# A change to a kernel

A Trainium2 kernel in raw Bass. Each change is traced through the code before it is run; then its result is given, and at the end why.

## The inputs

From the reference program:

~~~python
kernel_name = 'mk_xattn_ffn_d2_seqx_r8_58e187'
~~~

The reference program's inputs, by name, type and shape:

~~~text
x: float32 [32, 64, 256]
ctx_1024: float32 [32, 64, 128]
L0_xattn_Wq: float32 [256, 256]
L0_xattn_bq: float32 [256]
L0_xattn_Wk: float32 [128, 256]
L0_xattn_bk: float32 [256]
L0_xattn_Wv: float32 [128, 256]
L0_xattn_bv: float32 [256]
L0_xattn_Wkv_dca: float32 [128, 512]
L0_xattn_bkv_dca: float32 [512]
L0_xattn_qn_w: float32 [16]
L0_xattn_qn_b: float32 [16]
L0_xattn_kn_w: float32 [16]
L0_xattn_kn_b: float32 [16]
L0_xattn_kn_dca_w: float32 [16]
L0_xattn_kn_dca_b: float32 [16]
L0_xattn_Wo: float32 [256, 256]
L0_xattn_bo: float32 [256]
L0_ffn_gate_w: float32 [256, 768]
L0_ffn_up_w: float32 [256, 768]
L0_ffn_down_w: float32 [768, 256]
L0_ffn_gate_scale: float32 [768]
L0_ffn_up_scale: float32 [768]
L0_ffn_down_scale: float32 [256]
L1_xattn_Wq: float32 [256, 2048]
L1_xattn_Wk: float32 [128, 2048]
L1_xattn_Wv: float32 [128, 2048]
L1_xattn_Wo: float32 [2048, 256]
L1_xattn_gq: float32 [128]
L1_xattn_gk: float32 [128]
L1_ffn_w_gating: float32 [2, 256, 1024]
L1_ffn_w_linear: float32 [1024, 256]
~~~

## The kernel

This version passes the check below. Parts that the changes do not touch are left out, as marked.

~~~python
from contextlib import ExitStack
import numpy as np
import concourse.bass as bass
from concourse import mybir
F32 = mybir.dt.float32
F32R = mybir.dt.float32r
BF16 = mybir.dt.bfloat16
U32 = mybir.dt.uint32
U16 = mybir.dt.uint16
ALU = mybir.AluOpType
ACT = mybir.ActivationFunctionType
AX = mybir.AxisListType
P = 128
B, S, D, CD = 32, 64, 256, 128
ROWS = B * S
NT = ROWS // P
KD = D // P
PER = P // S
H = 16
# ... lines 20 to 33 left out
DH = 128
RMS_EPS = 1e-5
SCALE1 = DH ** -0.5
HC = 4
NC = H // HC
# ... lines 39 to 43 left out
W_CHUNK = 256
W0_CHUNKS = W0_COLS // W_CHUNK
NU = NT * NC
# ... lines 47 to 49 left out
def after(eng, sem, count):
    if isinstance(count, int) and count <= 0:
        return
    eng.wait_ge(sem, count)
# ... lines 54 to 70 left out
        for tp in range(2):
# ... lines 72 to 85 left out
def live(i, n):
    return not isinstance(i, int) or 0 <= i < n
def build(nc, A, out):
# ... lines 89 to 94 left out
    with root:
        def sb(stack, name, shape, dt=F32):
            return stack.enter_context(nc.sbuf_tensor(name, shape, dt))
        def sem(name):
            return root.enter_context(nc.semaphore(name))
        bank = [root.enter_context(nc.psum_tensor(f"bank{k}", [P, 512], F32)) for k in range(8)]
        x_sb = sb(root, "x_sb", [P, NT, D])
        ident = sb(root, "ident", [P, P])
        ones_col = sb(root, "ones_col", [P, 1])
        three_half = sb(root, "three_half", [P, 1])
        row_stats = sb(root, "row_stats", [P, NT, 2])
        row_bn = sb(root, "row_bn", [P, NT, 6])
# ... lines 107 to 124 left out
        w1_k = [w[:, KD * H * DH:W1_COLS] for w in (w1_hi, w1_lo)]
# ... lines 126 to 130 left out
        m_lo = sb(root, "m_lo", [P, H, D], F32R)
# ... lines 132 to 147 left out
        a_cT_hi = sb(sa, "a_cT_hi", [P, 2, 2, PER, 2, S], F32R)
        a_cT_lo = sb(sa, "a_cT_lo", [P, 2, 2, PER, 2, S], F32R)
# ... lines 150 to 158 left out
        v_blk = sb(sa, "v_blk", [P, 2, PER, KD, 4 * VSTEP])
        prob = sb(sa, "prob", [P, 2, H, S])
# ... lines 161 to 179 left out
        m_hi = sb(sm, "m_hi", [P, H, D], F32R)
        sv = ExitStack()
        wv_raw = sb(sv, "wv_raw", [P, H, DH])
        wo_raw = sb(sv, "wo_raw", [P, H, D])
        wvT = sb(sv, "wvT", [P, HC, CD])
        sv.close()
        sc = ExitStack()
        c_ctx = sb(sc, "c_ctx", [P, 2, CD])
        c_dup = sb(sc, "c_dup", [P, 2, PER, CD])
        c_dup_hi = sb(sc, "c_dup_hi", [P, 2, PER, CD], F32R)
        c_dup_lo = sb(sc, "c_dup_lo", [P, 2, PER, CD], F32R)
# ... lines 191 to 204 stand in the diff
        psums = sb(sc, "psums", [P, HC])
        pinv = sb(sc, "pinv", [P, 2, HC])
        pT_hi = sb(sc, "pT_hi", [P, HC // 2, P], F32R)
        pT_lo = sb(sc, "pT_lo", [P, HC // 2, P], F32R)
        z_hi = sb(sc, "z_hi", [P, HC, P], F32R)
        z_lo = sb(sc, "z_lo", [P, HC, P], F32R)
        sc.close()
# ... lines 212 to 248 left out
        row_steps = sem("row_steps")
# ... lines 250 to 258 left out
        wvo_in, g_in = sem("wvo_in"), sem("g_in")
        wvT_done, wvT_ready, m_done, m_hi_ready, m_lo_ready = sem("wvT_done"), sem("wvT_ready"), sem("m_done"), sem("m_hi_ready"), sem("m_lo_ready")
        c_ctx_in = [sem("c_ctx_in0"), sem("c_ctx_in1")]
        c_dup_in = [sem("c_dup_in0"), sem("c_dup_in1")]
        g_ready, sums_set = sem("g_ready"), sem("sums_set")
        c_xhat_ready, cxT_done, cxT_hi, cxT_lo = sem("c_xhat_ready"), sem("cxT_done"), sem("cxT_hi"), sem("cxT_lo")
        cT_done, cT_hi, cT_lo, dup_ready = sem("cT_done"), sem("cT_hi"), sem("cT_lo"), sem("dup_ready")
# ... lines 266 to 271 stand in the diff
            sem(n) for n in ("pmax_ready", "p_shifted", "p_scaled", "p_exp", "psum_ready", "pinv_ready", "p_ready")]
        pT_done, pT_hi_ready, pT_lo_ready = sem("pT_done"), sem("pT_hi_ready"), sem("pT_lo_ready")
        z_done, z_hi_ready, z_lo_ready, out_done, c_updated = [
            sem(n) for n in ("z_done", "z_hi_ready", "z_lo_ready", "out_done", "c_updated")]
        d_rounded, d_xhat_ready, dT_done, dT_ready = sem("d_rounded"), sem("d_xhat_ready"), sem("dT_done"), sem("dT_ready")
        d_gate_done, d_up_done, d_down_done = sem("d_gate_done"), sem("d_up_done"), sem("d_down_done")
        gate_b_ready, gelu_ready, up_b_ready, hid_b_ready, hid8_ready = [
            sem(n) for n in ("gate_b_ready", "gelu_ready", "up_b_ready", "hid_b_ready", "hid8_ready")]
# ... lines 280 to 285 stand in the diff
        LN_N = 4 + GUESS_N
        BIAS_DMAS = 4 + PER * (4 + 2 + 4)
        RS_N = NT + GUESS_N + NEWT_N
        def clip_u(n):
            return min(n, NU) if isinstance(n, int) else n
        def clip(n):
            return min(n, NT) if isinstance(n, int) else n
        def newton_steps(eng, done, base, y, half, tmp):
            for n in range(0, NEWT_N, 4):
                if n:
                    eng.wait_ge(done, base + n)
                eng.tensor_tensor(tmp, y, y, ALU.mult).then_inc(done, 1)
                eng.wait_ge(done, base + n + 1)
                eng.tensor_tensor(tmp, tmp, half, ALU.mult).then_inc(done, 1)
                eng.wait_ge(done, base + n + 2)
                eng.tensor_tensor(tmp, three_half[:, :].to_broadcast(tmp.shape), tmp, ALU.subtract).then_inc(done, 1)
                eng.wait_ge(done, base + n + 3)
                eng.tensor_tensor(y, y, tmp, ALU.mult).then_inc(done, 1)
        def first_guess(eng, done, base, half, var_sum, scale, eps, y):
            eng.tensor_scalar(half, var_sum, scale * 0.5, eps * 0.5, ALU.mult, ALU.add).then_inc(done, 1)
            eng.tensor_scalar(y, var_sum, scale, eps, ALU.mult, ALU.add).then_inc(done, 1)
            eng.wait_ge(done, base + 2)
            eng.tensor_scalar(y.bitcast(U32), y.bitcast(U32), 1, None, ALU.logical_shift_right).then_inc(done, 1)
            eng.wait_ge(done, base + 3)
            eng.tensor_scalar(y.bitcast(U32), y.bitcast(U32), -1.0, RSQRT_MAGIC, ALU.mult, ALU.add).then_inc(done, 1)
        def e4m3_magic(eng, done, base, w, magic, power=None):
# ... lines 312 to 317 left out
            eng.tensor_scalar(magic, power, E4M3_LEAST, 1.5 * 2.0 ** 20, ALU.max, ALU.mult).then_inc(done, 1)
        def row_rstd_all(dve, phase):
            base = phase * RS_N
            dve.wait_ge(row_steps, NT * (phase + 1))
            for t in range(NT):
                dve.bn_aggr(row_stats[:, t, :], row_bn[:, t, :]).then_inc(rs, 1)
            base += NT
            dve.wait_ge(rs, base)
            first_guess(dve, rs, base, row_u[:, :], row_stats[:, :, 1], 1.0, LN_EPS, row_rstd[:, :, 0])
            dve.wait_ge(rs, base + GUESS_N)
            newton_steps(dve, rs, base + GUESS_N, row_rstd[:, :, 0], row_u[:, :], row_v[:, :])
            dve.wait_ge(rs, base + GUESS_N + NEWT_N)
        @block.sync
        def _(sp):
            sp.dma_start(x_sb[:, :, :], x_dram).then_inc(x_in, 16)
# ... lines 333 to 347 left out
            for b in range(PER):
# ... lines 349 to 402 left out
            for g in range(NG):
                rows = slice(GT * g, GT * (g + 1))
                sp.wait_ge(d_updated, GT * (g + 1))
                sp.dma_start(out_dram[:, rows, :], x_sb[:, rows, :]).then_inc(stored, 16)
            sp.wait_ge(stored, NG * 16)
        @block.gpsimd
        def _(pool):
            pool.memset(ident[:, :], 0.0).then_inc(consts, 1)
            pool.memset(ones_col[:, :], 1.0).then_inc(consts, 1)
            pool.memset(three_half[:, :], 1.5).then_inc(consts, 1)
            pool.wait_ge(consts, 3)
            pool.affine_select(out=ident[:, :], in_=ident[:, :], compare_op=ALU.not_equal, fill=1.0,
# ... lines 415 to 422 left out
            def step(i, k):
                t, par, nxt = i - 2, k % 2, (k + 1) % 2
                if live(t, NT):
                    pool.wait_ge(inv_ready, t + 1)
                    pool.tensor_tensor(prob[:, par, :, 0:MAIN], prob[:, par, :, 0:MAIN],
                                       sinv[:, par, 0, :].unsqueeze(2).to_broadcast([P, H, MAIN]), ALU.mult).then_inc(prob_ready, 1)
                    pool.tensor_tensor(prob[:, par, :, MAIN:S], prob[:, par, :, MAIN:S],
                                       sinv[:, par, 1, :].unsqueeze(2).to_broadcast([P, H, DCA]), ALU.mult).then_inc(prob_ready, 1)
                t = i
                if live(t, NT):
                    pool.wait_ge(xhat_ready, t + 1)
                    pool.tensor_tensor(x_sb[:, t, :], x_sb[:, t, :], bo_bc[:, :], ALU.add).then_inc(x_biased, 1)
                    pool.wait_ge(ln_steps, LN_N * t + LN_N)
                    base = NEWT_N * t
                    newton_steps(pool, newton, base, qk_rstd[:, :], qk_half[:, :], qk_tmp[:, :])
                    pool.wait_ge(scaled, t + 1)
                    after(pool, t_done, t - 1)
                    for s in range(2):
                        heads = qk_norm[:, s * H:(s + 1) * H, :]
                        pool.tensor_tensor(heads, heads, ln_w[:, s, :].unsqueeze(1).to_broadcast([P, H, HD0]),
                                           ALU.mult).then_inc(affine, 1)
                    for s in range(2):
                        pool.wait_ge(affine, AFF_N * t + 1 + s)
                        pool.tensor_tensor(
                            qk_pad[:, par, s, :, :, 0:HD0].rearrange("p c g d -> p g c d"),
                            qk_norm[:, s * H:(s + 1) * H, :].rearrange("p (g c) d -> p g c d", g=GRP),
                            ln_b[:, s, :].unsqueeze(1).unsqueeze(1).to_broadcast([P, GRP, NCH, HD0]),
                            ALU.add).then_inc(affine, 1)
                c = i + 1
                if live(c, W0_CHUNKS):
                    pool.wait_ge(magic_steps, 2 * c + 2)
                    cols = bass.ds(c * W_CHUNK, W_CHUNK)
                    magic = rnd[:, nxt, :]
                    pool.tensor_tensor(w0_raw[:, cols], w0_raw[:, cols], magic, ALU.add).then_inc(w0_steps, 1)
                    pool.wait_ge(w0_steps, 2 * c + 1)
                    pool.tensor_tensor(w0[:, cols], w0_raw[:, cols], magic, ALU.subtract).then_inc(w0_steps, 1)
            run_steps(pool, A_FIRST, A_LOOP0, A_LOOP1, A_LAST, 2, step)
            def step(g, j, par):
                u = J0 * g + j
                cols = bass.ds(u * W_CHUNK, W_CHUNK)
                pool.wait_ge(w2_magic, 2 * (u + 1))
                pool.tensor_tensor(w2_raw[:, cols], w2_raw[:, cols], rnd[:, par, :], ALU.add).then_inc(w2_added, 1)
                pool.wait_ge(hid_hi_ready, u + 1)
                pool.tensor_tensor(hid_lo[:, par, :], hid[:, par, :], hid_hi[:, par, :].bitcast(F32), ALU.subtract).then_inc(hid_lo_ready, 1)
# ... lines 467 to 485 stand in the diff
            run_units(pool, step, tile)
            def rounded(t, k):
                pool.wait_ge(d_magic, 2 * (t + 1))
                pool.tensor_tensor(d_xhat[:, k, :], d_xhat[:, k, :], d_rnd[:, k, :], ALU.add).then_inc(d_rounded, 1)
                pool.wait_ge(d_rounded, t + 1)
                pool.tensor_tensor(d_xhat[:, k, :], d_xhat[:, k, :], d_rnd[:, k, :], ALU.subtract).then_inc(d_xhat_ready, 1)
            for t in range(GT):
                rounded(t, t % 2)
            def hidden8(u, par):
                pool.wait_ge(hid_added, u + 1)
                after(pool, d_down_done, u - 1)
                pool.tensor_tensor(hid8[:, par, :], hid_r[:, par, :], h_rnd[:, par, :], ALU.subtract).then_inc(hid8_ready, 1)
# ... lines 498 to 506 left out
        def _(dve):
            dve.wait_ge(w_hi_ready, 3)
            main = wraw[:, 0:2 * D].rearrange("p (h two d) -> p two h d", two=2, d=HD0)
            dve.tensor_tensor(wkv_lo[:, :, 0, :].rearrange("p s (h d) -> p s h d", d=HD0), main,
                              wkv_hi[:, :, 0, :].bitcast(F32).rearrange("p s (h d) -> p s h d", d=HD0), ALU.subtract).then_inc(w_lo_ready, 1)
            dve.tensor_tensor(wkv_lo[:, :, 1, :], wraw[:, 2 * D:4 * D].rearrange("p (s n) -> p s n", s=2),
                              wkv_hi[:, :, 1, :].bitcast(F32), ALU.subtract).then_inc(w_lo_ready, 1)
            dve.tensor_tensor(wq_lo[:, :, :], wraw[:, 4 * D:6 * D].rearrange("p (k n) -> p k n", k=KD),
                              wq_hi[:, :, :].bitcast(F32), ALU.subtract).then_inc(w_lo_ready, 1)
            dve.wait_ge(consts, 4)
            dve.wait_ge(x_in, 16)
            for t in range(NT):
                dve.bn_stats(row_bn[:, t, :], x_sb[:, t, :]).then_inc(row_steps, 1)
# ... lines 520 to 522 left out
            def step(i, k):
# ... lines 524 to 526 left out
                if live(t, NT):
                    after(dve, xT_done, t - 1)
                    dve.tensor_scalar(a_xhat[:, nxt, :], x_sb[:, t, :], row_stats[:, t, 0:1], row_rstd[:, t, :],
                                      ALU.subtract, ALU.mult).then_inc(xhat_ready, 1)
                t = i
                if live(t, NT):
# ... lines 533 to 536 left out
                    dve.tensor_tensor(flat, bank[1][:, :], bqk[:, :, :].rearrange("p s n -> p (s n)"), ALU.add).then_inc(ln_steps, 1)
                    dve.wait_ge(ln_steps, base + 1)
                    dve.tensor_reduce(qk_mean[:, :], qk_cent[:, :, :], AX.X, ALU.add).then_inc(ln_steps, 1)
                    dve.wait_ge(ln_steps, base + 2)
                    dve.tensor_scalar(qk_mean[:, :], qk_mean[:, :], 1.0 / HD0, None, ALU.mult).then_inc(ln_steps, 1)
                    dve.wait_ge(ln_steps, base + 3)
                    dve.tensor_tensor(qk_cent[:, :, :], qk_cent[:, :, :],
                                      qk_mean[:, :].unsqueeze(2).to_broadcast([P, 2 * H, HD0]), ALU.subtract).then_inc(cent_ready, 1)
                t = i - 2
                if live(t, NT):
                    dve.wait_ge(exp_ready, 2 * t + 2)
                    dve.tensor_reduce(ssum[:, 0, :], prob[:, par, :, 0:MAIN], AX.X, ALU.add).then_inc(sum_ready, 1)
                    dve.tensor_reduce(ssum[:, 1, :], prob[:, par, :, MAIN:S], AX.X, ALU.add).then_inc(sum_ready, 1)
# ... lines 550 to 560 left out
                if live(t, NT):
                    dve.wait_ge(s_group, GRP * (t + 1))
                    for c in range(2):
                        half = bank[5 + c][:, :].rearrange("p (h s) -> p h s", s=S)
                        hh = slice(c * H // 2, (c + 1) * H // 2)
# ... lines 566 to 574 left out
                if live(t, NT):
                    dve.wait_ge(max_ready, 4 * (t + 1))
                    after(dve, pt_done, t - 1)
                    for c in range(2):
                        half = bank[5 + c][:, :].rearrange("p (h s) -> p h s", s=S)
                        hh = slice(c * H // 2, (c + 1) * H // 2)
# ... lines 581 to 592 left out
                if live(t, NT):
# ... lines 594 to 597 left out
                    for seg, (lo, hi) in enumerate(((0, MAIN), (MAIN, S))):
                        for cp in range(2):
                            keys = bank[0][:, D:D + P].rearrange("p (b s) -> p b s", b=PER)[:, :, lo:hi]
# ... lines 601 to 626 left out
            def transposed_lo(t, k):
                dve.wait_ge(fT_hi, t + 1)
                cols = bass.ds(t * P, P)
# ... lines 630 to 634 left out
            def step(g, j, par):
# ... lines 636 to 640 left out
                if j < J0:
# ... lines 642 to 644 left out
                    dve.scalar_tensor_tensor(hid[:, par, :], bank[2 + par][:, :], up_sc[:, j:j + 1], silu[:, par, :],
                                             ALU.mult, ALU.mult).then_inc(hid_ready, 1)
                if more:
                    transposed_lo(t, j % 2)
                cols = bass.ds(u * W_CHUNK, W_CHUNK)
                dve.wait_ge(w1_hi_ready, u + 1)
                dve.tensor_tensor(w1_lo[:, cols], w1_raw[:, cols], w1_hi[:, cols].bitcast(F32), ALU.subtract).then_inc(w1_lo_ready, 1)
                after(dve, w2_ready, u - 1)
                e4m3_magic(dve, w2_magic, 2 * u, w2_raw[:, cols], rnd[:, par, :])
# ... lines 654 to 657 left out
            def round_w2(u, par):
                cols = bass.ds(u * W_CHUNK, W_CHUNK)
                dve.wait_ge(w2_added, u + 1)
                dve.tensor_tensor(w2[:, cols], w2_raw[:, cols], rnd[:, par, :], ALU.subtract).then_inc(w2_ready, 1)
            def group_output(g):
                for b in range(2):
# ... lines 664 to 667 left out
                    rows = x_sb[:, bass.ds(GT * g + 2 * b, 2), :]
                    dve.tensor_tensor(y_tmp[:, :, :], two, down_sc[:, :].unsqueeze(1).to_broadcast([P, 2, D]), ALU.mult).then_inc(f_scaled, 1)
                    dve.wait_ge(f_scaled, 2 * g + b + 1)
                    dve.tensor_tensor(rows, y_tmp[:, :, :], rows, ALU.add).then_inc(f_updated, 2)
                    dve.wait_ge(f_updated, GT * g + 2 * b + 2)
                    for r in range(2):
                        dve.bn_stats(row_bn[:, GT * g + 2 * b + r, :], x_sb[:, GT * g + 2 * b + r, :]).then_inc(row_steps, 1)
# ... lines 675 to 677 left out
            for n in range(H // 2):
                dve.wait_ge(m_hi_ready, n + 1)
                dve.tensor_tensor(m_lo[:, 2 * n:2 * n + 2, :].rearrange("p h n -> p (h n)"), bank[1 + n % 2][:, :],
                                  m_hi[:, 2 * n:2 * n + 2, :].bitcast(F32).rearrange("p h n -> p (h n)"), ALU.subtract).then_inc(m_lo_ready, 1)
            dve.wait_ge(m_lo_ready, H // 2)
            dve.memset(sums[:, :, :], 1.0).then_inc(sums_set, 1)
            dve.wait_ge(sums_set, 1)
            dve.wait_ge(g_in, 2 * 16)
            dve.tensor_tensor(gk_q[:, :], gq_gk[:, 0:1], gq_gk[:, 1:2], ALU.mult).then_inc(g_ready, 1)
            row_rstd_all(dve, 2)
            def xhat(t, k):
                after(dve, cxT_done, t - 1)
                dve.tensor_scalar(c_xhat[:, k, :], x_sb[:, t, :], row_stats[:, t, 0:1], row_rstd[:, t, :],
                                  ALU.subtract, ALU.mult).then_inc(c_xhat_ready, 1)
            def xhat_lo(t, k):
                dve.wait_ge(cxT_hi, t + 1)
                cols = bass.ds(t * P, P)
                dve.tensor_tensor(xT_lo[:, :, cols], bank[6 + k][:, 0:D].rearrange("p (k n) -> p k n", k=KD),
                                  xT_hi[:, :, cols].bitcast(F32), ALU.subtract).then_inc(cxT_lo, 1)
            def all_xhat(t, k):
                if live(t, NT):
                    xhat(t, k)
                if live(t - 1, NT):
                    xhat_lo(t - 1, 1 - k)
            run_steps(dve, 0, 2, NT, NT + 1, 2, all_xhat)
            def ctx_lo(t, tp):
                dve.wait_ge(cT_hi, t + 1)
                dve.tensor_tensor(c_cT_lo[:, tp, :], bank[4][:, D:D + P], c_cT_hi[:, tp, :].bitcast(F32), ALU.subtract).then_inc(cT_lo, 1)
# ... lines 706 to 767 stand in the diff
                dve.tensor_scalar(d_xhat[:, k, :], x_sb[:, t, :], row_stats[:, t, 0:1], row_rstd[:, t, :],
                                  ALU.subtract, ALU.mult).then_inc(d_normed, 1)
                dve.wait_ge(d_normed, t + 1)
                e4m3_magic(dve, d_magic, 2 * t, d_xhat[:, k, :], d_rnd[:, k, :])
            for t in range(GT):
                transposed8(t, t % 2)
            def step(g, j, par):
                u = J1 * g + j
# ... lines 776 to 783 left out
            def hidden8(u, par):
                dve.wait_ge(up_b_ready, u + 1)
                dve.wait_ge(gelu_ready, u + 1)
                dve.tensor_tensor(hid_b[:, par, :], gelu_b[:, par, :], up_b[:, par, :], ALU.mult).then_inc(hid_b_ready, 1)
# ... lines 788 to 791 left out
                dve.tensor_tensor(hid_r[:, par, :], hid_b[:, par, :], h_rnd[:, par, :], ALU.add).then_inc(hid_added, 1)
            def group_output8(g):
                for b in range(2):
# ... lines 795 to 798 left out
                    rows = x_sb[:, bass.ds(GT * g + 2 * b, 2), :]
                    dve.tensor_copy(y_b[:, :, :], two).then_inc(d_rounded_y, 1)
                    dve.wait_ge(d_rounded_y, 2 * g + b + 1)
                    dve.tensor_tensor(rows, y_b[:, :, :], rows, ALU.add).then_inc(d_updated, 2)
# ... lines 803 to 806 left out
        def _(act):
            act.wait_ge(w_in, 5 * 16)
            main = wraw[:, 0:2 * D].rearrange("p (h two d) -> p two h d", two=2, d=HD0)
            act.activation(wkv_hi[:, :, 0, :].rearrange("p s (h d) -> p s h d", d=HD0), main, ACT.Copy).then_inc(w_hi_ready, 1)
            act.activation(wkv_hi[:, :, 1, :], wraw[:, 2 * D:4 * D].rearrange("p (s n) -> p s n", s=2), ACT.Copy).then_inc(w_hi_ready, 1)
            act.activation(wq_hi[:, :, :], wraw[:, 4 * D:6 * D].rearrange("p (k n) -> p k n", k=KD), ACT.Copy).then_inc(w_hi_ready, 1)
            act.wait_ge(zeros, 4)
            def step(i, k):
                par, nxt = k % 2, (k + 1) % 2
                t = i
                if live(t, NT):
                    act.wait_ge(cent_ready, t + 1)
                    after(act, ln_steps, LN_N * (t - 1) + 4)
                    act.activation(qk_sq[:, :, :], qk_cent[:, :, :], ACT.Square).then_inc(sq_ready, 1)
                t = i - 1
                if live(t, NT):
                    act.wait_ge(t_done, t + 1)
                    after(act, s_group, GRP * t)
                    for s in range(2):
                        act.activation(qkT[:, s, :, :].rearrange("p c n -> p (c n)"), bank[3 + s][:, :], ACT.Copy).then_inc(t_evac, 1)
                t = i - 2
                if live(t, NT):
                    act.wait_ge(pt_done, t + 1)
                    after(act, o_done, t)
                    for s in range(2):
                        act.activation(probT[:, 4 * s:4 * s + 4, :].rearrange("p c n -> p (c n)"), bank[3 + s][:, :], ACT.Copy).then_inc(pt_evac, 1)
                t = i - 1
                if live(t, NT):
                    act.wait_ge(shifted, 4 * (t + 1))
                    for lo, hi in ((0, MAIN), (MAIN, S)):
                        act.activation(prob[:, nxt, :, lo:hi], prob[:, nxt, :, lo:hi], ACT.Exp, scale=SCALE0).then_inc(exp_ready, 1)
                t = i + 1
                if live(t, NT):
                    act.wait_ge(xT_done, t + 1)
                    after(act, v_done, t - 1)
                    act.activation(a_xT_hi[:, nxt, :, :], bank[0][:, 0:D].rearrange("p (k n) -> p k n", k=KD), ACT.Copy).then_inc(xT_hi_ready, 1)
                    keys = bank[0][:, D:D + P].rearrange("p (b s) -> p b s", b=PER)
                    for seg, (lo, hi) in enumerate(((0, MAIN), (MAIN, S))):
                        act.activation(a_cT_hi[:, nxt, seg, :, :, lo:hi],
                                       keys[:, :, lo:hi].unsqueeze(2).to_broadcast([P, PER, 2, hi - lo]), ACT.Copy).then_inc(xT_hi_ready, 1)
                t = i - 2
                if live(t, NT):
                    act.wait_ge(o_done, t + 1)
                    after(act, y_done, t)
                    act.activation(oT[:, :, :].rearrange("p k n -> p (k n)"), bank[7][:, 0:D], ACT.Copy).then_inc(o_evac, 1)
            run_steps(act, A_FIRST, A_LOOP0, A_LOOP1, A_LAST, 2, step)
            def transposed_hi(t, k):
                act.wait_ge(fT_done, t + 1)
                act.activation(xT_hi[:, :, bass.ds(t * P, P)], bank[6 + k][:, 0:D].rearrange("p (k n) -> p k n", k=KD), ACT.Copy).then_inc(fT_hi, 1)
# ... lines 856 to 858 left out
            def hidden_hi(u, par):
                act.wait_ge(hid_ready, u + 1)
                after(act, down_done, u - 1)
                act.activation(hid_hi[:, par, :], hid[:, par, :], ACT.Copy).then_inc(hid_hi_ready, 1)
            def step(g, j, par):
# ... lines 864 to 866 left out
                act.activation(silu[:, par, :], bank[par][:, :], ACT.Silu, scale=gate_sc[:, j:j + 1]).then_inc(silu_ready, 1)
# ... lines 868 to 872 left out
                cols = bass.ds(u * W_CHUNK, W_CHUNK)
                act.activation(w1_hi[:, cols], w1_raw[:, cols], ACT.Copy).then_inc(w1_hi_ready, 1)
            run_groups(act, J0, 0, step)
            hidden_hi(NG * J0 - 1, 1)
            for n in range(H // 2):
                if n % 2 == 0:
                    act.wait_ge(wvT_done, n // 2 + 1)
                    after(act, m_done, n)
                    act.activation(wvT[:, :, :].rearrange("p h n -> p (h n)"), bank[0][:, :], ACT.Copy).then_inc(wvT_ready, 1)
                act.wait_ge(m_done, n + 1)
                act.activation(m_hi[:, 2 * n:2 * n + 2, :].rearrange("p h n -> p (h n)"), bank[1 + n % 2][:, :], ACT.Copy).then_inc(m_hi_ready, 1)
            def all_xhat(t, k):
                act.wait_ge(cxT_done, t + 1)
                act.activation(xT_hi[:, :, bass.ds(t * P, P)], bank[6 + k][:, 0:D].rearrange("p (k n) -> p k n", k=KD), ACT.Copy).then_inc(cxT_hi, 1)
            run_steps(act, 0, 2, NT, NT, 2, all_xhat)
            def ctx_hi(t, tp):
                act.wait_ge(cT_done, t + 1)
                after(act, k_done, NC * (t - 1))
                act.activation(c_cT_hi[:, tp, :], bank[4][:, D:D + P], ACT.Copy).then_inc(cT_hi, 1)
            ctx_hi(0, 0)
            act.wait_ge(g_ready, 1)
            def step(t, i, k, c):
                par = k % 2
# ... lines 896 to 929 stand in the diff
                act.activation(c_dup_hi[:, tp, :, :], c_dup[:, tp, :, :], ACT.Copy).then_inc(dup_hi, 1)
            run_units(act, step, tile)
            def transposed_evac(t, k):
                act.wait_ge(dT_done, t + 1)
                act.activation(xT8[:, :, bass.ds(t * P, P)], bank[6 + k][:, 0:D].rearrange("p (k n) -> p k n", k=KD), ACT.Copy).then_inc(dT_ready, 1)
            for t in range(GT):
                transposed_evac(t, t % 2)
            def step(g, j, par):
# ... lines 938 to 940 left out
                act.activation(gate_b[:, par, :], bank[par][:, :], ACT.Copy).then_inc(gate_b_ready, 1)
# ... lines 942 to 951 left out
        def three(out_, w, v, start, stop, last_of=None):
            (wh, wl), (vh, vl) = w, v
            nc.tensor.matmul(out_, wh, vh, start=start, stop=False)
            nc.tensor.matmul(out_, wh, vl, start=False, stop=False)
            return nc.tensor.matmul(out_, wl, vh, start=False, stop=stop)
        def each_once(cT):
            return cT.rearrange("p b c s -> p (b c s)")[:, S:3 * S]
        @block.tensor
        def _(pe):
# ... lines 961 to 963 left out
            def step(i, k):
                par, nxt = k % 2, (k + 1) % 2
                t = i
                if live(t, NT):
# ... lines 968 to 970 left out
                    for kk in range(KD):
                        last = three(bank[1][:, 0:D], (a_xT_hi[:, par, kk, :], a_xT_lo[:, par, kk, :]),
                                     (wq_hi[:, kk, :], wq_lo[:, kk, :]), kk == 0, kk == KD - 1)
                    for seg in range(2):
                        last = three(bank[1][:, D:2 * D], (each_once(a_cT_hi[:, par, seg]), each_once(a_cT_lo[:, par, seg])),
# ... lines 976 to 978 left out
                if live(t, NT):
                    pe.wait_ge(affine, AFF_N * (t + 1))
                    after(pe, pt_evac, 2 * (t - 1))
                    for s in range(2):
                        for c in range(NCH):
                            last = nc.tensor.transpose(bank[3 + s][:, c * P:(c + 1) * P],
                                                       qk_pad[:, nxt, s, c, :, :].rearrange("p g d -> p (g d)"), ident[:, :])
                    last.then_inc(t_done, 1)
                t = i
                if live(t, NT):
                    after(pe, v_ready, 4 * t)
                    for b in range(PER):
                        for seg in range(2):
                            last = three(bank[2][:, b * D:(b + 1) * D],
# ... lines 993 to 1059 left out
            def down(g, j, par):
# ... lines 1061 to 1064 left out
                for r in range(GT):
                    for n, part in enumerate((hid_hi, hid_lo)):
# ... lines 1067 to 1071 left out
            def step(g, j, par):
# ... lines 1073 to 1076 left out
                for s, (done, free) in enumerate(((gate_done, silu_ready), (up_done, hid_ready))):
# ... lines 1078 to 1095 left out
            for n in range(H // 2):
                if n % 2 == 0:
                    after(pe, wvT_ready, n // 2)
                    for hh in range(HC):
                        last = nc.tensor.transpose(bank[0][:, hh * P:(hh + 1) * P], wv_raw[:, 2 * n + hh, :], ident[:, :])
# ... lines 1101 to 1108 left out
            def all_xhat(t, k):
                pe.wait_ge(c_xhat_ready, t + 1)
                after(pe, cxT_lo, t - 1)
                for kk in range(KD):
                    last = nc.tensor.transpose(bank[6 + k][:, kk * P:(kk + 1) * P], c_xhat[:, k, kk * P:(kk + 1) * P], ident[:, :])
                last.then_inc(cxT_done, 1)
            run_steps(pe, 0, 2, NT, NT, 2, all_xhat)
            pe.wait_ge(cxT_lo, NT)
            def ctx_T(t, tp):
                pe.wait_ge(c_ctx_in[tp], 8 * (t - tp) + 16)
                nc.tensor.transpose(bank[4][:, D:D + P], c_ctx[:, tp, :], ident[:, :]).then_inc(cT_done, 1)
            ctx_T(0, 0)
            def step(t, i, k, c):
                par, tp = k % 2, k // NC
# ... lines 1123 to 1149 stand in the diff
                        for kk in range(KD):
                            last = three(bank[0][:, hh * P:(hh + 1) * P], tuple(w[:, kk, h * DH:(h + 1) * DH] for w in w1_q),
                                         (xT_hi[:, kk, rows], xT_lo[:, kk, rows]), kk == 0, kk == KD - 1)
# ... lines 1153 to 1200 stand in the diff
                pe.wait_ge(d_xhat_ready, t + 1)
                after(pe, dT_ready, t - 1)
                for kk in range(KD):
                    last = nc.tensor.transpose(bank[6 + k][:, kk * P:(kk + 1) * P], d_xhat[:, k, kk * P:(kk + 1) * P], ident[:, :])
                last.then_inc(dT_done, 1)
            for t in range(GT):
                transposed8(t, t % 2)
            def down8(g, j, par):
# ... lines 1209 to 1217 left out
            def step(g, j, par):
# ... lines 1219 to 1222 left out
                for s, (done, free) in enumerate(((d_gate_done, gate_b_ready), (d_up_done, up_b_ready))):
# ... lines 1224 to 1243 left out
def kernel(**inputs):
# ... lines 1245 to 1252 left out
    out = nc.dram_tensor("out_x", (B, S, D), F32, kind="ExternalOutput").ap()
# ... lines 1254 to 1256 left out
~~~

## The check

Each version is built for the chip and then run in the instruction-level simulator with its race detector on. The run must end, and the outputs must be finite and agree with the reference within bounds. A version can fail by a data race, a semaphore race, a deadlock, NaN or inf, wrong values, a read of memory that it has not written, or a refusal by the build. The simulator fills memory that was never written with NaN and refuses most reads of bytes that still belong to an earlier tile.

## Change 1, to the kernel above

~~~diff
--- before.py
+++ after.py
@@ -191,14 +191,14 @@
         c_cT_hi = sb(sc, "c_cT_hi", [P, 2, P], F32R)
         c_cT_lo = sb(sc, "c_cT_lo", [P, 2, P], F32R)
         gk_q = sb(sc, "gk_q", [P, 1])
-        qT = sb(sc, "qT", [P, 4, HC, P])
+        qT = sb(sc, "qT", [P, 2, HC, P])
         q_sq = sb(sc, "q_sq", [P, 2, HC, P])
         k_sq = sb(sc, "k_sq", [P, HC, DH])
         k_sc = sb(sc, "k_sc", [P, 2, HC, DH])
         kT = sb(sc, "kT", [P, 2, HC, P])
         sums = sb(sc, "sums", [P, 2, 2 * HC])
         half1 = sb(sc, "half1", [P, 2 * HC])
-        rstd1 = sb(sc, "rstd1", [P, 2 * HC])
+        rstd1 = sb(sc, "rstd1", [P, 2, 2 * HC])
         tmp1 = sb(sc, "tmp1", [P, 2 * HC])
         pr = sb(sc, "pr", [P, 2, HC, S])
         pmax = sb(sc, "pmax", [P, HC])
@@ -266,6 +266,7 @@
         k_done, k_sq_ready, k_sum_ready, k_scaled = sem("k_done"), sem("k_sq_ready"), sem("k_sum_ready"), sem("k_scaled")
         q_done, qT_ready, q_sq_ready, q_sum_ready = sem("q_done"), sem("qT_ready"), sem("q_sq_ready"), sem("q_sum_ready")
         guess1, newton1 = sem("guess1"), sem("newton1")
+        s_done, z_even = sem("s_done"), sem("z_even")
         dup_hi = sem("dup_hi")
         kT_done, kT_ready, sq_done = sem("kT_done"), sem("kT_ready"), sem("sq_done")
         pmax_ready, p_shifted, p_scaled, p_exp, psum_ready, pinv_ready, p_ready = [
@@ -280,6 +281,7 @@
         d_normed, d_magic = sem("d_normed"), sem("d_magic")
         h_magic, hid_added = sem("h_magic"), sem("hid_added")
         d_rounded_y, d_updated = sem("d_rounded_y"), sem("d_updated")
+        k_bank = (bank[1], bank[7])
         block = root.enter_context(nc.Block())
         A_FIRST, A_LOOP0, A_LOOP1, A_LAST = -1, 5, NT - 1, NT + 3
         GUESS_N, NEWT_N, AFF_N = 4, 12, 4
@@ -467,19 +469,20 @@
             run_groups(pool, J0, 0, step)
             def step(t, i, k, c):
                 par = k % 2
-                if live(i, NU + 2):
+                u = i - 2
+                if live(u, NU):
+                    pool.wait_ge(p_shifted, u + 1)
+                    pool.wait_ge(newton1, NEWT_N * i)
+                    pool.tensor_tensor(pr[:, par, :, :], pr[:, par, :, :],
+                                       rstd1[:, 1 - par, HC:2 * HC].unsqueeze(2).to_broadcast([P, HC, S]), ALU.mult).then_inc(p_scaled, 1)
+                u = i - 3
+                if live(u, NU):
+                    pool.wait_ge(pinv_ready, u + 1)
+                    pool.tensor_tensor(pr[:, 1 - par, :, :], pr[:, 1 - par, :, :],
+                                       pinv[:, 1 - par, :].unsqueeze(2).to_broadcast([P, HC, S]), ALU.mult).then_inc(p_ready, 1)
+                if live(i, NU + 1):
                     pool.wait_ge(guess1, GUESS_N * (i + 1))
-                    newton_steps(pool, newton1, NEWT_N * i, rstd1[:, :], half1[:, :], tmp1[:, :])
-                u = i - 2
-                if live(u, NU):
-                    pool.wait_ge(p_shifted, u + 1)
-                    pool.wait_ge(newton1, NEWT_N * (i + 1))
-                    pool.tensor_tensor(pr[:, par, :, :], pr[:, par, :, :],
-                                       rstd1[:, HC:2 * HC].unsqueeze(2).to_broadcast([P, HC, S]), ALU.mult).then_inc(p_scaled, 1)
-                if live(u, NU):
-                    pool.wait_ge(pinv_ready, u + 1)
-                    pool.tensor_tensor(pr[:, par, :, :], pr[:, par, :, :],
-                                       pinv[:, par, :].unsqueeze(2).to_broadcast([P, HC, S]), ALU.mult).then_inc(p_ready, 1)
+                    newton_steps(pool, newton1, NEWT_N * i, rstd1[:, par, :], half1[:, :], tmp1[:, :])
             def tile(t, tp):
                 pool.wait_ge(dup_hi, t + 1)
                 pool.tensor_tensor(c_dup_lo[:, tp, :, :], c_dup[:, tp, :, :], c_dup_hi[:, tp, :, :].bitcast(F32), ALU.subtract).then_inc(dup_ready, 1)
@@ -706,62 +709,62 @@
             ctx_lo(0, 0)
             def step(t, i, k, c):
                 par = k % 2
+                u = i - 1
+                if live(u, NU):
+                    dve.wait_ge(newton1, NEWT_N * (u + 1))
+                    after(dve, kT_done, u - 1)
+                    dve.tensor_tensor(k_sc[:, 1 - par, :, :], k_bank[1 - par][:, :].rearrange("p (h n) -> p h n", n=DH),
+                                      rstd1[:, 1 - par, 0:HC].unsqueeze(2).to_broadcast([P, HC, DH]), ALU.mult).then_inc(k_scaled, 1)
                 if live(i, NU):
                     dve.wait_ge(k_sq_ready, i + 1)
                     dve.tensor_reduce(sums[:, par, 0:HC], k_sq[:, :, :], AX.X, ALU.add).then_inc(k_sum_ready, 1)
-                if live(i, NU + 2):
+                if live(i, NU + 1):
                     dve.wait_ge(k_sum_ready, clip_u(i + 1))
-                    if live(i - 2, NU):
-                        dve.wait_ge(q_sum_ready, i - 1)
-                    if live(i - 3, NU):
-                        dve.wait_ge(p_scaled, i - 2)
-                    first_guess(dve, guess1, GUESS_N * i, half1[:, :], sums[:, par, :], 1.0 / DH, RMS_EPS, rstd1[:, :])
+                    after(dve, q_sum_ready, i)
+                    after(dve, p_scaled, i - 2)
+                    first_guess(dve, guess1, GUESS_N * i, half1[:, :], sums[:, par, :], 1.0 / DH, RMS_EPS, rstd1[:, par, :])
+                if c == 2 and live(i + 2, NU):
+                    ctx_lo(t + 1, 1 - k // NC)
+                if c == 0 and live(i - 5, NU):
+                    output(t - 2)
                 u = i - 2
                 if live(u, NU):
-                    dve.wait_ge(sq_done, i)
-                    s4 = bank[3][:, 0:HC * S].rearrange("p (h s) -> p h s", s=S)
+                    dve.wait_ge(p_exp, u + 1)
+                    dve.tensor_reduce(psums[:, :], pr[:, par, :, :], AX.X, ALU.add).then_inc(psum_ready, 1)
+                u = i - 4
+                if live(u, NU):
+                    dve.wait_ge(z_hi_ready, u + 1)
+                    dve.tensor_tensor(z_lo[:, :, :].rearrange("p h n -> p (h n)"), bank[5][:, :],
+                                      z_hi[:, :, :].bitcast(F32).rearrange("p h n -> p (h n)"), ALU.subtract).then_inc(z_lo_ready, 1)
+                u = i - 2
+                if live(u, NU):
+                    dve.wait_ge(psum_ready, u + 1)
+                    dve.reciprocal(pinv[:, par, :], psums[:, :]).then_inc(pinv_ready, 1)
+                u = i - 1
+                s4 = bank[3][:, 0:HC * S].rearrange("p (h s) -> p h s", s=S)
+                if live(u, NU):
+                    dve.wait_ge(s_done, u + 1)
                     dve.tensor_reduce(pmax[:, :], s4, AX.X, ALU.max).then_inc(pmax_ready, 1)
+                u = i - 3
+                if live(u, NU):
+                    dve.wait_ge(pT_hi_ready, u + 1)
+                    dve.tensor_tensor(pT_lo[:, :, :], bank[4][:, 0:HC // 2 * P].rearrange("p (c n) -> p c n", n=P),
+                                      pT_hi[:, :, :].bitcast(F32), ALU.subtract).then_inc(pT_lo_ready, 1)
+                if live(i, NU):
+                    dve.wait_ge(sq_done, i + 1)
+                    dve.tensor_copy(sums[:, 1 - par, HC:2 * HC], bank[3][:, HC * S:HC * S + HC]).then_inc(q_sum_ready, 1)
+                u = i - 1
+                if live(u, NU):
                     dve.wait_ge(pmax_ready, u + 1)
                     after(dve, pT_done, u - 1)
-                    dve.tensor_tensor(pr[:, par, :, :], s4, pmax[:, :].unsqueeze(2).to_broadcast([P, HC, S]), ALU.subtract).then_inc(p_shifted, 1)
-                if live(i - 1, NU):
-                    dve.wait_ge(sq_done, i)
-                    dve.tensor_copy(sums[:, 1 - par, HC:2 * HC], bank[3][:, HC * S:HC * S + HC]).then_inc(q_sum_ready, 1)
-                u = i - 3
-                if live(u, NU):
-                    dve.wait_ge(pT_hi_ready, u + 1)
-                    if c == 2 and live(i + 2, NU):
-                        dve.wait_ge(cT_hi, t + 2)
-                    after(dve, z_done, u)
-                    dve.tensor_tensor(pT_lo[:, :, :], bank[4][:, 0:HC // 2 * P].rearrange("p (c n) -> p c n", n=P),
-                                      pT_hi[:, :, :].bitcast(F32), ALU.subtract).then_inc(pT_lo_ready, 1)
-                if c == 2 and live(i + 2, NU):
-                    ctx_lo(t + 1, 1 - k // NC)
-                if live(i, NU):
-                    dve.wait_ge(newton1, NEWT_N * (i + 1))
-                    after(dve, kT_done, i - 1)
-                    dve.tensor_tensor(k_sc[:, par, :, :], bank[1][:, :].rearrange("p (h n) -> p h n", n=DH),
-                                      rstd1[:, 0:HC].unsqueeze(2).to_broadcast([P, HC, DH]), ALU.mult).then_inc(k_scaled, 1)
-                u = i - 2
-                if live(u, NU):
-                    dve.wait_ge(p_exp, u + 1)
-                    dve.tensor_reduce(psums[:, :], pr[:, par, :, :], AX.X, ALU.add).then_inc(psum_ready, 1)
-                    dve.wait_ge(psum_ready, u + 1)
-                    dve.reciprocal(pinv[:, par, :], psums[:, :]).then_inc(pinv_ready, 1)
-                u = i - 4
-                if c == 3 and live(u, NU):
-                    dve.wait_ge(out_done, u + 1)
-                    dve.tensor_tensor(x_sb[:, t - 1, :], bank[6][:, 0:D], x_sb[:, t - 1, :], ALU.add).then_inc(c_updated, 1)
-                    dve.wait_ge(c_updated, t)
-                    dve.bn_stats(row_bn[:, t - 1, :], x_sb[:, t - 1, :]).then_inc(row_steps, 1)
-                u = i - 3
-                if live(u, NU):
-                    dve.wait_ge(z_hi_ready, 2 * (u + 1))
-                    after(dve, out_done, u)
-                    for odd in range(2):
-                        dve.tensor_tensor(z_lo[:, odd::2, :], bank[5 + 2 * odd][:, 0:HC // 2 * P].rearrange("p (c n) -> p c n", n=P),
-                                          z_hi[:, odd::2, :].bitcast(F32), ALU.subtract).then_inc(z_lo_ready, 1)
+                    dve.tensor_tensor(pr[:, 1 - par, :, :], s4, pmax[:, :].unsqueeze(2).to_broadcast([P, HC, S]), ALU.subtract).then_inc(p_shifted, 1)
+            def output(t):
+                dve.wait_ge(out_done, NC * (t + 1))
+                dve.tensor_tensor(x_sb[:, t, :], bank[6][:, 0:D], x_sb[:, t, :], ALU.add).then_inc(c_updated, 1)
+                dve.wait_ge(c_updated, t + 1)
+                dve.bn_stats(row_bn[:, t, :], x_sb[:, t, :]).then_inc(row_steps, 1)
             run_units(dve, step, lambda t, tp: None)
+            output(NT - 1)
             row_rstd_all(dve, 3)
             def transposed8(t, k):
                 after(dve, dT_done, t - 1)
@@ -896,34 +899,34 @@
                 if live(i, NU):
                     act.wait_ge(k_done, i + 1)
                     after(act, k_sum_ready, i)
-                    act.activation(k_sq[:, :, :].rearrange("p h n -> p (h n)"), bank[1][:, :], ACT.Square).then_inc(k_sq_ready, 1)
+                    act.activation(k_sq[:, :, :].rearrange("p h n -> p (h n)"), k_bank[par][:, :], ACT.Square).then_inc(k_sq_ready, 1)
+                if c == 2 and live(i + 2, NU):
+                    ctx_hi(t + 1, 1 - k // NC)
+                u = i - 1
+                if live(u, NU):
+                    act.wait_ge(kT_done, u + 1)
+                    after(act, s_done, u - 1)
+                    act.activation(kT[:, 1 - par, :, :].rearrange("p h n -> p (h n)"), bank[2][:, :], ACT.Copy, scale=gk_q[:, :]).then_inc(kT_ready, 1)
+                u = i - 2
+                if live(u, NU):
+                    act.wait_ge(p_scaled, u + 1)
+                    act.activation(pr[:, par, :, :], pr[:, par, :, :], ACT.Exp, scale=SCALE1).then_inc(p_exp, 1)
+                u = i - 4
+                if live(u, NU):
+                    act.wait_ge(z_done, u + 1)
+                    after(act, out_done, u)
+                    act.activation(z_hi[:, :, :].rearrange("p h n -> p (h n)"), bank[5][:, :], ACT.Copy).then_inc(z_hi_ready, 1)
+                if live(i, NU):
                     act.wait_ge(q_done, i + 1)
                     after(act, sq_done, i - 1)
-                    act.activation(qT[:, k % 4, :, :].rearrange("p h n -> p (h n)"), bank[0][:, :], ACT.Copy).then_inc(qT_ready, 1)
                     act.activation(q_sq[:, par, :, :].rearrange("p h n -> p (h n)"), bank[0][:, :], ACT.Square).then_inc(q_sq_ready, 1)
-                u = i - 1
-                if live(u, NU):
-                    act.wait_ge(kT_done, u + 1)
-                    after(act, sq_done, u)
-                    act.activation(kT[:, 1 - par, :, :].rearrange("p h n -> p (h n)"), bank[2][:, :], ACT.Copy, scale=gk_q[:, :]).then_inc(kT_ready, 1)
+                    after(act, s_done, i - 1)
+                    act.activation(qT[:, par, :, :].rearrange("p h n -> p (h n)"), bank[0][:, :], ACT.Copy).then_inc(qT_ready, 1)
                 u = i - 3
                 if live(u, NU):
                     act.wait_ge(pT_done, u + 1)
                     after(act, z_done, u)
                     act.activation(pT_hi[:, :, :].rearrange("p c n -> p (c n)"), bank[4][:, 0:HC // 2 * P], ACT.Copy).then_inc(pT_hi_ready, 1)
-                if c == 2 and live(i + 2, NU):
-                    ctx_hi(t + 1, 1 - k // NC)
-                u = i - 2
-                if live(u, NU):
-                    act.wait_ge(p_scaled, u + 1)
-                    act.activation(pr[:, par, :, :], pr[:, par, :, :], ACT.Exp, scale=SCALE1).then_inc(p_exp, 1)
-                u = i - 3
-                if live(u, NU):
-                    act.wait_ge(z_done, u + 1)
-                    after(act, out_done, u)
-                    for odd in range(2):
-                        act.activation(z_hi[:, odd::2, :], bank[5 + 2 * odd][:, 0:HC // 2 * P].rearrange("p (c n) -> p c n", n=P),
-                                       ACT.Copy).then_inc(z_hi_ready, 1)
             def tile(t, tp):
                 after(act, z_done, NC * (t - 1))
                 act.wait_ge(c_dup_in[tp], 16 * (t - tp) + 32)
@@ -1123,27 +1126,37 @@
                 if live(i, NU):
                     if c == 0:
                         pe.wait_ge(cT_lo, t + 1)
-                    after(pe, k_scaled, i)
+                    after(pe, k_scaled, i - 1)
                     cols = slice(c * HC * DH, (c + 1) * HC * DH)
-                    three(bank[1][:, :], (c_cT_hi[:, tp, :], c_cT_lo[:, tp, :]), (w1_k[0][:, cols], w1_k[1][:, cols]), True, True).then_inc(k_done, 1)
-                u = i - 2
-                if live(u, NU):
-                    pe.wait_ge(kT_ready, u + 1)
-                    after(pe, q_sum_ready, i - 1)
-                    after(pe, p_shifted, u)
-                    for hh in range(HC):
+                    three(k_bank[par][:, :], (c_cT_hi[:, tp, :], c_cT_lo[:, tp, :]), (w1_k[0][:, cols], w1_k[1][:, cols]), True, True).then_inc(k_done, 1)
+                if c == 2 and live(i + 2, NU):
+                    after(pe, pT_lo_ready, i - 3)
+                    ctx_T(t + 1, 1 - tp)
+                u = i - 4
+                if live(u, NU):
+                    pe.wait_ge(pT_lo_ready, u + 1)
+                    if c == 0:
+                        pe.wait_ge(dup_ready, t)
+                    after(pe, z_lo_ready, u)
+                    for odd in range(2):
+                        if odd:
+                            pe.wait_ge(z_even, u + 1)
+                        keys = slice(odd * S, (odd + 1) * S)
                         for b in range(PER):
                             q = slice(b * S, (b + 1) * S)
-                            last = nc.tensor.matmul(bank[3][q, hh * S:(hh + 1) * S], qT[:, (k + 2) % 4, hh, q], kT[:, par, hh, q], start=True, stop=True)
-                if live(i - 1, NU):
-                    pe.wait_ge(q_sq_ready, i)
-                    after(pe, q_sum_ready, i - 1)
+                            last = three(bank[5][:, odd * HC // 2 * P:(odd + 1) * HC // 2 * P].rearrange("p (c n) -> p c n", n=P)[:, :, q],
+                                         (c_dup_hi[keys, 1 - tp, b, :], c_dup_lo[keys, 1 - tp, b, :]),
+                                         (pT_hi[keys, :, q], pT_lo[keys, :, q]), True, True)
+                        last.then_inc(z_done if odd else z_even, 1)
+                u = i - 1
+                if live(u, NU):
+                    pe.wait_ge(k_scaled, u + 1)
+                    after(pe, kT_ready, u)
                     for hh in range(HC):
-                        last = nc.tensor.matmul(bank[3][:, HC * S + hh:HC * S + hh + 1], q_sq[:, 1 - par, hh, :], ones_col[:, :], start=True, stop=True)
-                if live(i - 1, NU + 1):
-                    last.then_inc(sq_done, 1)
+                        last = nc.tensor.transpose(bank[2][:, hh * P:(hh + 1) * P], k_sc[:, 1 - par, hh, :], ident[:, :])
+                    last.then_inc(kT_done, 1)
                 if live(i, NU):
-                    after(pe, q_sq_ready, i)
+                    after(pe, qT_ready, i)
                     rows = bass.ds(t * P, P)
                     for hh in range(HC):
                         h = HC * c + hh
@@ -1153,48 +1166,40 @@
                     last.then_inc(q_done, 1)
                 u = i - 1
                 if live(u, NU):
-                    pe.wait_ge(k_scaled, u + 1)
-                    after(pe, kT_ready, u)
+                    pe.wait_ge(kT_ready, u + 1)
+                    pe.wait_ge(qT_ready, u + 1)
+                    after(pe, p_shifted, u)
                     for hh in range(HC):
-                        last = nc.tensor.transpose(bank[2][:, hh * P:(hh + 1) * P], k_sc[:, 1 - par, hh, :], ident[:, :])
-                    last.then_inc(kT_done, 1)
+                        for b in range(PER):
+                            q = slice(b * S, (b + 1) * S)
+                            last = nc.tensor.matmul(bank[3][q, hh * S:(hh + 1) * S], qT[:, 1 - par, hh, q], kT[:, 1 - par, hh, q], start=True, stop=True)
+                    last.then_inc(s_done, 1)
                 u = i - 3
-                if c == 2 and live(i + 2, NU):
-                    after(pe, pT_lo_ready, u)
-                    ctx_T(t + 1, 1 - tp)
                 if live(u, NU):
                     pe.wait_ge(p_ready, u + 1)
                     after(pe, pT_lo_ready, u)
-                    if c == 3:
+                    if c == 2:
                         pe.wait_ge(cT_lo, clip(t + 2))
                     for hp in range(HC // 2):
                         last = nc.tensor.transpose(bank[4][:, hp * P:(hp + 1) * P],
                                                    pr[:, 1 - par, 2 * hp:2 * hp + 2, :].rearrange("p h s -> p (h s)"), ident[:, :])
                     last.then_inc(pT_done, 1)
+                if live(i, NU):
+                    pe.wait_ge(q_sq_ready, i + 1)
+                    after(pe, q_sum_ready, i)
+                    for hh in range(HC):
+                        last = nc.tensor.matmul(bank[3][:, HC * S + hh:HC * S + hh + 1], q_sq[:, par, hh, :], ones_col[:, :], start=True, stop=True)
+                    last.then_inc(sq_done, 1)
                 u = i - 4
                 if live(u, NU):
-                    pe.wait_ge(z_lo_ready, 2 * (u + 1))
+                    pe.wait_ge(z_lo_ready, u + 1)
                     if c == 0:
                         after(pe, c_updated, t - 1)
-                    for hh in range(HC):
+                    for n, hh in enumerate((0, 2, 1, 3)):
                         h = HC * c + hh
-                        last = three(bank[6][:, 0:D], (z_hi[:, hh, :], z_lo[:, hh, :]), (m_hi[:, h, :], m_lo[:, h, :]), h == 0, h == H - 1)
+                        last = three(bank[6][:, 0:D], (z_hi[:, n, :], z_lo[:, n, :]), (m_hi[:, h, :], m_lo[:, h, :]),
+                                     c == 0 and n == 0, c == NC - 1 and n == HC - 1)
                     last.then_inc(out_done, 1)
-                u = i - 3
-                if live(u, NU):
-                    zp = tp if c == 3 else 1 - tp
-                    pe.wait_ge(pT_lo_ready, u + 1)
-                    if c == 3:
-                        pe.wait_ge(dup_ready, t + 1)
-                    after(pe, z_lo_ready, 2 * u)
-                    for odd in range(2):
-                        keys = slice(odd * S, (odd + 1) * S)
-                        for b in range(PER):
-                            q = slice(b * S, (b + 1) * S)
-                            last = three(bank[5 + 2 * odd][:, 0:HC // 2 * P].rearrange("p (c n) -> p c n", n=P)[:, :, q],
-                                         (c_dup_hi[keys, zp, b, :], c_dup_lo[keys, zp, b, :]),
-                                         (pT_hi[keys, :, q], pT_lo[keys, :, q]), True, True)
-                    last.then_inc(z_done, 1)
             run_units(pe, step, lambda t, tp: None)
             pe.wait_ge(w2_ready, NG * J0)
             def transposed8(t, k):
~~~

### Trace

1. Hunks in diff order.
   - Buffers: `qT` shrinks from 4 slots to 2, and `rstd1` gains a slot dimension of 2.
   - Semaphores `s_done` and `z_even` are added.
   - `k_bank = (bank[1], bank[7])` is added.
   - Pool: the p-scale (unit i-2) and the p-normalise (now unit i-3) move ahead of Newton. `live(i, NU + 2)` becomes `NU + 1`.
   - DVE: `k_sc` of unit i-1 comes first, then the k sum, guess, `ctx_lo`, `output(t - 2)`, psums, `z_lo` (unit i-4), the reciprocal, pmax (unit i-1), `pT_lo`, the q-sum copy (unit i), and the shift (unit i-1).
   - ACT: the order changes. `q_sq` precedes `qT`, and `z_hi` is one write from bank 5.
   - PE: k goes to alternating banks, z (unit i-4) goes to halves of bank 5 with `z_even` between them, and scores (unit i-1) signal `s_done`. The q-square sums (unit i) signal `sq_done`, and the out matmuls read z in order 0,2,1,3.

2. Shapes and `rstd1` slots. Is the right reciprocal root used for the scores?
   - The copy at step i writes `sums[:, 1 - par, HC:2 * HC]` with q of unit i. Guess i+1 reads that slot, so guess n holds k of unit n and q of unit n-1.
   - The p-scale at step i is for unit i-2, whose q is in guess i-1, slot `1 - par`, complete at `newton1` 12*i. The line `pool.wait_ge(newton1, NEWT_N * i)` matches.
   - `k_sc` of unit i-1 uses slot `1 - par` and waits 12*(u+1) = 12*i.
   - Overwrite: guess i writes slot par of guess i-2, whose q half serves unit i-3. `after(dve, p_scaled, i - 2)` covers it, and the k half was read by DVE a step earlier, before guess i-1, whose Newton the `k_sc` wait on 12*i awaits. `half1` and `tmp1` are single, but the `k_sc` wait on 12*i precedes guess i. At i=NU, u=NU-1 is still live, so this holds there too.

3. k banks. Bank 7 was the odd half of z and is now free of it. The k matmul of unit i waits `k_scaled` i-1, so unit i-2 has been scaled out of that bank. Its Square read precedes that through `k_sum_ready`, guess and Newton. The reuse is ordered.

4. z in bank 5. Keys 0:64 and 64:128 are different row tiles writing one bank, which the Trainium skill's PSUM page names as a collision.
   - `pe.wait_ge(z_even, u + 1)` sits between the halves, and `z_even` rises once per unit on the last even matmul, so it reads u+1 then.
   - From one unit to the next, `after(pe, z_lo_ready, u)` requires the previous evacuation, which requires the previous `z_done`.
   - Each `three` group is finished before the next start clears bits. The data stays.
   - The slot order is evens then odds, so n=0..3 maps to heads 0,2,1,3, as `enumerate((0, 2, 1, 3))` reads them.
   - For c==0 at unit i-4 the tile is t-1: `dup_ready` t and slot `1 - tp` agree.

5. Bank 4. `ctx_T` at c==2 waits `pT_lo_ready` i-3, so units through i-4 are evacuated. The pT transposes of unit i-3 then wait `cT_lo` at clip(t+2) when c==2, so `ctx_hi` and `ctx_lo` have read the bank. The two uses are separated.

6. `qT` with 2 slots: ACT writes slot par after `s_done` i-1, which is scores through unit i-2. That is the previous owner. PE's q matmuls into bank 0 wait `qT_ready` i. `q_sq` of unit i-1 was awaited at the sums of step i-1.

7. `output(t - 2)` at c==0: for i=8, t=2, `out_done` 4 comes from steps 4 to 7. PE at i=8 waits `c_updated` 1, which that call supplies. At i=NU it handles NT-2, and the call after the loop handles NT-1. No cycle arises: DVE psums wait for ACT's exp, which waits on Pool's scale, which waits on the shift from DVE step i-1. `run_units` and the placement of `tile` are left out, so that part rests unseen.

8. Bank 3, which holds scores in columns 0:256 and q-square sums in columns 256:260. Formerly one `sq_done` covered both writes, and pmax, shift and copy all waited on it. Now PE at step i does the following:
   - scores of unit i-1 (waits `kT_ready` i, `qT_ready` i, `p_shifted` i-1), then `s_done` i;
   - pT of unit i-3;
   - sums of unit i into `bank[3][:, HC * S + hh:...]` after only `q_sq_ready` i+1 and `q_sum_ready` i.

   DVE at step i waits `s_done` i and runs `dve.tensor_reduce(pmax[:, :], s4, ...)`, a read of bank 3 on all partitions. It later waits `sq_done` i+1 for the copy, and then shifts.

   Is the sums write ordered against the pmax read?

9. Run i=1.
   - PE issues q of unit 1, then scores of unit 0, giving `s_done` 1. No pT exists (u=-2).
   - It then needs `q_sq_ready` 2 and `q_sum_ready` 1. `q_sum_ready` 1 comes from DVE step 0. `q_sq_ready` 2 comes from ACT after `q_done` 2, and `sq_done` i-1 is 0, so that wait is skipped. Neither needs `pmax_ready` 1.
   - DVE has `s_done` 1 and starts pmax of unit 0. PE's four one-column matmuls write bank 3 in the same window.

10. Middle trip, i=10: look for a longer chain from pmax of unit 9 to the sums of unit 10.
    - PE's pT waits `p_ready` 8, from `pinv_ready` 8 at DVE step 9. `q_sum_ready` 10 is DVE step 9.
    - `q_sq_ready` 11 follows ACT's exp of unit 8 (`p_scaled` 9, from `p_shifted` 9 at DVE step 9) and `z_hi` of unit 6. The cT wait is only at c==2 and is supplied by `ctx_lo`, ahead of pmax in DVE order.
    - All of these precede DVE's pmax of step 10. In the other direction pmax waits only `s_done`, which PE signals before the sums.
    - No order exists either way.

11. Is it harmful, given disjoint columns? The PSUM page says a TensorE write and a VectorE access to one bank and quadrant collide even at disjoint columns, and the hardware does not arbitrate. Both accesses span all four quadrants. The shift is safe because it follows the copy's wait on `sq_done`. The pmax read is not.

12. The other bank 3 order, sums copy (DVE step i-1) against scores at PE step i: scores need `kT_ready` i, hence `k_scaled` i, a later DVE instruction than the copy. In-order DVE covers it.

13. Weighing. Buffer slots, `z_even`, bank 4 and bank 7 hold. The single fault is the bank 3 overlap between the pmax read of unit i-1 and the sums matmuls of unit i, unordered from i=1 onwards and closely timed. No deadlock or wrong index was found to precede it. The forecast is a PSUM bank conflict reported as a data race.

Verdict before the run: it fails with a data race (chance of passing: 12 in 100).

### Result

The version failed with a data race.

~~~text
PsumBankConflict: PSUM bank conflict (core 0): DVE READ(bank3) and the earlier PE WRITE(bank3) both use PSUM bank 3, partitions 0-31, and nothing orders them: the earlier instruction is PE instruction #2043 and engine DVE is only synchronized with PE instructions through #2039.
Prior Instruction I-7835 :  PE Matmult out=[dt.float32@bank3_set+259:[[512, 128], [1, 1]]] in=[dt.float32@ones_col_set:[[1, 128], [1, 1]], dt.float32@q_sq_set+896:[[1024, 128], [1, 128]]] start_tensor_calc=True stop_tensor_calc=True tile_size=(128, 128) tile_position=(0, 0)  update:S[sq_done]++1
Current Instruction I-3517 : DVE TensorReduce wait:S[s_done]>=1 out=[dt.float32@pmax_set:[[4, 128], [1, 4]]] in=[dt.float32@bank3_set:[[512, 128], [64, 4], [1, 64]]] op=AluOpType.max axis=AxisListType.X  update:S[pmax_ready]++1
~~~

## Trying a fix

Step 8 of the trace found it, and step 9 gives the message's case: PE I-7835 writes column 259 (256 + 3) of bank3, while DVE I-3517, released by s_done 1, takes pmax of unit 0. The sums must wait for pmax_ready i.

~~~diff
--- before.py
+++ after.py
@@ -1187,4 +1187,5 @@
                 if live(i, NU):
                     pe.wait_ge(q_sq_ready, i + 1)
+                    after(pe, pmax_ready, i)
                     after(pe, q_sum_ready, i)
                     for hh in range(HC):
~~~

With the wait, the pmax read of unit i-1 ends before the sums of unit i touch bank 3; the copy and shift still follow sq_done. At i=0 the wait is skipped. DVE's pmax needs s_done i, which PE signals earlier in the step, and nothing that comes from those sums, so no deadlock appears. The left-out lines of run_units, tile placement and the context loads could still hide a second fault. Chance of passing: 86 in 100.

The patched version passed the check.

The pass confirms that the one added wait, `after(pe, pmax_ready, i)`, orders the bank 3 pair; the patched version was not run on a chip. It cures the fault and keeps the split semaphores. It gives up the overlap of the pmax read of unit i-1 with the sums of unit i, and the out matmuls queue behind that wait. Placing the pmax reduce after DVE's wait on `sq_done` would be another place to mend.

## Why change 1 failed

The deciding rule is on the Trainium skill's PSUM page: a TensorE write and a VectorE access to one bank and quadrant collide even at disjoint columns, so two engines' accesses have to be ordered by bank and quadrant, not by address. Before the change pmax waited on `sq_done`, raised only after both PE writes. On a chip an overlap in time could raise `PSUM_COLLISION` and give a wrong reduce; no chip run of this kernel is shown.

The trace in hindsight. The forecast was right. Steps 8, 9 and 11 decided it, and step 10's counts hold at i=10: `p_ready` 8, `q_sum_ready` 10, `q_sq_ready` 11 and `p_scaled` 9 all rest on DVE work ahead of pmax.

Step 7 rests partly on left-out lines (`run_units`). The first run stopped at bank 3 and settled nothing beyond it. The patched version passed with one added PE wait, so the slot, `z_even`, bank 4 and bank 7 lines stood as the change wrote them, which supports steps 2 to 6. The pass also bears out step 7: no deadlock appeared.

To carry over. When one completion semaphore shared by two PE writes into a PSUM bank is split in two, check that every access by another engine to the bank's quadrants that the other write touches still waits for that write, or is finished before it, even if the columns are disjoint.
